# A change to a kernel

A Trainium2 kernel in raw Bass. Each change is traced through the code before it is run; then its result is given, and at the end why.

## The inputs

From the reference program:

~~~python
kernel_name = 'mk_decoder_postln_d2_seqx_r8_69ca25'
~~~

The reference program's inputs, by name, type and shape:

~~~text
x: float32 [4, 256, 256]
ctx_512: float32 [4, 256, 64]
L0_attn_w_q: float32 [256, 2048]
L0_attn_b_q: float32 [2048]
L0_attn_w_k: float32 [256, 2048]
L0_attn_b_k: float32 [2048]
L0_attn_w_v: float32 [256, 2048]
L0_attn_b_v: float32 [2048]
L0_attn_w_o: float32 [2048, 256]
L0_attn_b_o: float32 [256]
L0_xattn_Wq: float32 [64, 64]
L0_xattn_Wk: float32 [64, 64]
L0_xattn_gamma_raw: float32 []
L0_ffn_weight: float32 [256, 256]
L0_ffn_scale: float32 [256]
L0_ffn_expert_masks: float32 [32, 256, 256]
L0_ffn_router_w: float32 [32, 256]
L1_attn_Wq: float32 [256, 2048]
L1_attn_Wk: float32 [256, 512]
L1_attn_Wv: float32 [256, 512]
L1_attn_Wo: float32 [2048, 256]
L1_attn_head_scale: float32 [1, 16, 1, 1]
L1_xattn_W_k: float32 [64, 64]
L1_xattn_b_k: float32 [64]
L1_xattn_ln_gamma: float32 [256]
L1_xattn_ln_beta: float32 [256]
L1_ffn_w_router: float32 [256, 16]
L1_ffn_we1: float32 [16, 256, 128]
L1_ffn_we3: float32 [16, 256, 128]
L1_ffn_we2: float32 [16, 128, 256]
L1_ffn_ws1: float32 [256, 512]
L1_ffn_ws3: float32 [256, 512]
L1_ffn_ws2: float32 [512, 256]
~~~

## The kernel

This version passes the check below. Parts that the changes do not touch are left out, as marked.

~~~python
import concourse.bass as bass
from concourse import mybir
from contextlib import ExitStack
F32 = mybir.dt.float32
F32R = mybir.dt.float32r
BF16 = mybir.dt.bfloat16
ALU = mybir.AluOpType
ACT = mybir.ActivationFunctionType
AX = mybir.AxisListType
P = 128
B, T, D = 4, 256, 256
NT = B * T // P
KC = D // P
NTOK = B * T
HALF = NTOK // 2
BANK = 512
HEADS, DH = 16, 128
GROUP = 4
GROUPS = HEADS // GROUP
SCALE = DH ** -0.5
DC = 64
# ... lines 22 to 27 left out
HALF_TILES = (range(0, NT // 2), range(NT // 2, NT))
class Count:
    def __init__(self, sem):
        self.sem, self.base, self.n = sem, 0, 0
    def inc(self, instruction):
        instruction.then_inc(self.sem, 1)
        self.n += 1
        return self.base + self.n
    def enter(self, i, per_turn):
        self.entry, self.per_turn = self.base + self.n, per_turn
        self.base, self.n = self.entry + i * per_turn, 0
    def leave(self, turns):
        assert self.n == self.per_turn, (self.n, self.per_turn)
        self.base, self.n = self.entry + turns * self.per_turn, 0
    @property
    def now(self):
        return self.base + self.n
def f32(ap):
    return ap.bitcast(F32)
class Chip:
    pass
def decoder(nc, a, out, upto=99):
    with ExitStack() as ctx:
        c = Chip()
        c.nc, c.a, c.out = nc, a, out
        c.sem = lambda name: ctx.enter_context(nc.semaphore(name))
        sb = lambda name, shape, dt=F32: ctx.enter_context(nc.sbuf_tensor(name, shape, dt))
        c.banks = [ctx.enter_context(nc.psum_tensor(f"bank{i}", [P, BANK], F32)) for i in range(8)]
        c.x = sb("x", [P, NT, D])
        c.xt_hi, c.xt_lo = sb("xt_hi", [P, KC, NTOK], F32R), sb("xt_lo", [P, KC, NTOK], F32R)
# ... lines 58 to 64 left out
        c.bias_t = sb("bias_t", [P, 3 * HEADS])
        c.rt_hi, c.rt_lo = sb("rt_hi", [P, KC, EXPERTS0], F32R), sb("rt_lo", [P, KC, EXPERTS0], F32R)
        c.tern = sb("tern", [P, KC, D], BF16)
        c.rows = sb("rows", [P, 5, D])
# ... lines 69 to 83 stand in the diff
    nc = c.nc
    s = c.sem("s_dump")
    with nc.Block() as block:
        @block.sync
        def _(sp):
            sp.dma_start(c.out.rearrange("b (t p) d -> p (b t) d", p=P), c.x[:]).then_inc(s, 16)
            sp.wait_ge(s, 16)
def mm3(nc, out, l_hi, l_lo, r_hi, r_lo, start, stop):
    nc.tensor.matmul(out, l_hi, r_hi, start=start, stop=False)
# ... lines 93 to 99 stand in the diff
        ctx_nat = sb("ctx_nat", [P, NT, DC])
        ctxt_hi, ctxt_lo = sb("ctxt_hi", [DC, NTOK], F32R), sb("ctxt_lo", [DC, NTOK], F32R)
        w_nat = sb("w_nat", [DC, 3, DC])
# ... lines 103 to 113 left out
        s_x, s_ctx, s_w, s_const, s_bias, s_rows = (c.sem(f"su_{n}") for n in ("x", "ctx", "w", "const", "bias", "rows"))
        s_tr = c.sem("su_tr")
        s_hi = c.sem("su_hi")
        s_lo = c.sem("su_lo")
        s_pool = c.sem("su_pool")
        bank = c.banks
        with nc.Block() as block:
# ... lines 121 to 126 stand in the diff
                sp.dma_start(w_nat[:, 2], a["L1_xattn_W_k"]).then_inc(s_w, 16)
# ... lines 128 to 134 stand in the diff
                sp.dma_start(g_raw[:], a["L0_xattn_gamma_raw"].partition_broadcast(P)).then_inc(s_bias, 16)
                sp.dma_start(c.rows[:, ROW_BK, 0:DC], a["L1_xattn_b_k"].partition_broadcast(P)).then_inc(s_rows, 16)
                sp.dma_start(c.rows[:, ROW_BK, DC:P], a["L1_xattn_b_k"].partition_broadcast(P)).then_inc(s_rows, 16)
                for r, n in ((ROW_BO, "L0_attn_b_o"), (ROW_SCALE, "L0_ffn_scale"), (ROW_GAMMA, "L1_xattn_ln_gamma"), (ROW_BETA, "L1_xattn_ln_beta")):
                    sp.dma_start(c.rows[:, r], a[n].partition_broadcast(P)).then_inc(s_rows, 16)
            @block.tensor
            def _(pe):
# ... lines 142 to 155 left out
                pe.wait_ge(s_x, 16)
# ... lines 157 to 162 left out
                for i in range(3):
                    for h in range(2):
# ... lines 165 to 169 left out
                        mm3(nc, b[:], w_hi, w_lo, ctxt_hi[:, cols], ctxt_lo[:, cols], True, True).then_inc(s_tr, 1)
# ... lines 171 to 185 left out
            def _(act):
                hi = Count(s_hi)
# ... lines 188 to 205 left out
                for i in range(3):
                    for h in range(2):
# ... lines 208 to 210 left out
                        dst = (qt_hi, kt_hi, c.kvt_hi)[i][:, h * HALF:(h + 1) * HALF]
# ... lines 212 to 215 left out
                for h in range(2):
                    act.wait_ge(s_lo, 15 + h)
                    hi.inc(nc.scalar.activation(c.kv_hi[:, 4 * h:4 * h + 4], kv[:, 4 * h:4 * h + 4], ACT.Copy))
                for b in range(B):
                    act.wait_ge(s_tr, 16 + b)
                    src = bank[(7, 0, 1, 2)[b]][:].rearrange("p (h n) -> p h n", h=2)
                    nc.scalar.activation(c.sim[:, 2 * b:2 * b + 2], src, ACT.Copy, scale=1.0 / 16)
# ... lines 223 to 230 stand in the diff
                    cols = slice(h * HALF, (h + 1) * HALF)
                    lo.inc(nc.vector.tensor_tensor(ctxt_lo[:, cols], bank[h][0:DC], f32(ctxt_hi[:, cols]), ALU.subtract))
                dve.wait_ge(s_hi, 3)
                small = bank[2][0:DC, 0:3 * DC].rearrange("k (i n) -> k i n", i=3)
                nc.vector.tensor_tensor(wt_lo[:, :, 0], small, f32(wt_hi[:, :, 0]), ALU.subtract)
                lo.inc(nc.vector.tensor_tensor(wt_lo[:, :, 1], small, f32(wt_hi[:, :, 1]), ALU.subtract))
# ... lines 237 to 257 left out
                for h in range(2):
                    dve.wait_ge(s_hi, 15 + h)
                    lo.inc(nc.vector.tensor_tensor(c.kv_lo[:, 4 * h:4 * h + 4], kv[:, 4 * h:4 * h + 4], f32(c.kv_hi[:, 4 * h:4 * h + 4]), ALU.subtract))
                dve.wait_ge(s_hi, 8)
                n = lo.inc(nc.vector.tensor_scalar(g_den[:], g_exp[:], 1.0, None, ALU.add))
                dve.wait_ge(s_lo, n)
# ... lines 264 to 272 stand in the diff
                n = own.inc(nc.gpsimd.tensor_scalar(w0[:], w0b[:], -1.0, 12582912.0, ALU.max, ALU.add))
                pool.wait_ge(s_pool, n)
                nc.gpsimd.tensor_scalar(c.tern[:], w0[:], -12582912.0, None, ALU.add)
# ... lines 276 to 293 stand in the diff
    OU = NT // 2
    RING = 3
    first, n = {}, 0
    for h in range(1, GROUP + 1):
        first["proj", h + 1] = n
        n += len(units(h + 1))
# ... lines 300 to 307 left out
    def ring_bank(step, u):
        return c.banks[5 + (BEFORE + first[step] + u) % RING]
    def taken(g, step, u):
# ... lines 311 to 322 stand in the diff
        attended = sb("attended", [DH, NTOK])
        ot_hi, ot_lo = sb("ot_hi", [DH, GROUP, NTOK], F32R), sb("ot_lo", [DH, GROUP, NTOK], F32R)
# ... lines 325 to 341 stand in the diff
        s_ot_hi, s_ot_lo = S("ot_hi"), S("ot_lo")
        s_seen = S("seen")
        s_rope = S("rope")
        s_scores, s_peak, s_exp, s_norm = S("scores"), S("peak"), S("exp"), S("norm")
        s_pt, s_pt_free = S("pt"), S("pt_free")
        s_dve = S("dve")
        def scores_bank(b, q):
            return (0, b * P, P) if q == 0 else (1 + b // 2, (b % 2) * T, T)
        def proj_index(g, h, u):
            return (g + h // GROUP) * PROJ + (PROJ_TO[h % GROUP] + u)
# ... lines 352 to 404 stand in the diff
                        pool.wait_ge(s_taken, taken(g, ("proj", h), u))
                        nc.gpsimd.tensor_tensor(dst, along[:, u % 2], across[:, u % 2], ALU.add).then_inc(s_rope, 1)
                def low(g, h):
                    for half in range(2):
                        pool.wait_ge(s_ot_hi, g * (2 * GROUP) + (2 * h + half + 1))
                        cols = slice(half * HALF, (half + 1) * HALF)
                        nc.gpsimd.tensor_tensor(ot_lo[:, h, cols], attended[:, cols], f32(ot_hi[:, h, cols]), ALU.subtract).then_inc(s_ot_lo, 1)
                def turn(g, more):
# ... lines 413 to 421 left out
                    if more:
                        split_v(g + 1)
                        split_proj(g, 5)
                        rotate(g, 4)
                    low(g, 2)
                    if more:
                        split_o(g)
                        rotate(g, 5)
# ... lines 430 to 445 stand in the diff
                pe.sem_inc(s_proj, PROJ)
                pe.sem_inc(s_v, VU)
                pe.sem_inc(s_o, OU)
                def claim(g, step, u):
                    pe.wait_ge(s_taken, number(g, step, u) + 1)
                    return ring_bank(step, u)
                def proj(g, h):
# ... lines 453 to 459 stand in the diff
                            last = mm3(nc, bank[:], hi[:, k, s:s + DH], lo[:, k, s:s + DH], c.xt_hi[:, k, cols], c.xt_lo[:, k, cols], k == 0, k == KC - 1)
                        last.then_inc(s_proj, 1)
                def values(g):
                    pe.wait_ge(s_split_v, g + 2)
                    per = NT // VU
                    for u in range(VU):
                        bank = claim(g, "v", u)
                        for i in range(per):
# ... lines 468 to 474 stand in the diff
                    if rope:
                        pe.wait_ge(s_rope, proj_index(g, h, len(units(h))))
                    elif h > 1:
                        pe.wait_ge(s_taken, taken(g, ("proj", h), len(units(h)) - 1))
                    else:
                        pe.wait_ge(s_taken, taken(g, ("proj", GROUP + 1), len(units(h)) - 1) - U)
                    pe.wait_ge(s_exp, g * (GROUP * NT) + (h + 1) * NT)
                    for q in range(2):
                        for b in range(B):
                            i, at, width = scores_bank(b, q)
# ... lines 485 to 490 left out
                def transposes(g, h):
                    for slot in range(3 * B):
# ... lines 493 to 498 left out
                        i, at, width = scores_bank(b, min(j, 1))
# ... lines 500 to 517 left out
                def output(g):
                    pe.wait_ge(s_split_o, g + 1)
                    pe.wait_ge(s_ot_lo, g * (2 * GROUP) + (2 * GROUP + 2))
                    for u in range(OU):
                        bank = claim(g, "o", u)
# ... lines 523 to 529 stand in the diff
                    pe.wait_ge(s_split_o, g + 1)
                    pe.wait_ge(s_ot_lo, g * (2 * GROUP) + (2 * heads.stop + 2))
                    pe.wait_ge(s_exp, (g + 1) * (GROUP * NT) + NT)
                    if 3 in units:
                        pe.wait_ge(s_pt_free, (g + 1) * (GROUP * 3) + 2)
                    for u in units:
                        if 0 in heads:
                            nc.tensor.matmul(c.banks[u][:], c.ident_bf[:], c.zero[:].broadcast_to([P, BANK]), start=True, stop=False)
# ... lines 538 to 544 stand in the diff
                def turn(g, more):
                    for h in range(1, GROUP + 1):
                        if more or h < GROUP:
                            scores(g, h)
# ... lines 549 to 569 left out
            def _(act):
                act.sem_inc(s_exp, NT)
                act.sem_inc(s_pt_free, 2)
                def exps(g, h):
                    for q in range(2):
                        for b in range(B):
                            i, at, width = scores_bank(b, q)
# ... lines 577 to 581 left out
                def pt(g, h):
                    for i in range(3):
                        act.wait_ge(s_pt, g * (3 * GROUP) + (3 * h + i + 1))
                        nc.scalar.activation(probs_t[:, i * BANK:(i + 1) * BANK], c.banks[3 + (3 * h + i) % 2][:], ACT.Copy).then_inc(s_pt_free, 1)
                def pv(g, h):
                    for half in range(2):
# ... lines 588 to 591 left out
                        dst, src = attended[:, half * HALF:(half + 1) * HALF], ring_bank(("pv", h), half)[:]
# ... lines 593 to 597 left out
                    for half in range(2):
                        act.wait_ge(s_attended, g * (2 * GROUP) + (2 * h + half + 1))
                        cols = slice(half * HALF, (half + 1) * HALF)
                        nc.scalar.activation(ot_hi[:, h, cols], attended[:, cols], ACT.Copy).then_inc(s_ot_hi, 1)
# ... lines 602 to 609 left out
                if rope:
                    act.wait_ge(s_table, 48)
# ... lines 612 to 616 left out
            def _(dve):
                own = Count(s_dve)
                dve.sem_inc(s_taken, RING)
                def proj(g, h, u):
                    n = proj_index(g, h, u)
                    what, half = units(h)[u]
# ... lines 623 to 645 left out
                def peaks(g, h):
                    for i in range(3):
                        dve.wait_ge(s_scores, g * (3 * GROUP) + (3 * h + i + 1))
                        n, rows = rows_of(i)
                        done = own.inc(nc.vector.tensor_reduce(peak[:, n:n + rows], c.banks[i][:].rearrange("p (r k) -> p r k", r=rows), AX.X, ALU.max))
                        dve.wait_ge(s_dve, done)
                        nc.vector.tensor_scalar(neg_peak[:, n:n + rows], peak[:, n:n + rows], -SCALE, None, ALU.mult).then_inc(s_peak, 1)
                def norm(g, h, i):
                    n, rows = rows_of(i)
                    dve.wait_ge(s_exp, g * (GROUP * NT) + ((h + 1) * NT + n + rows))
                    done = own.inc(nc.vector.reciprocal(row_inv[:, h % 2, n:n + rows], row_sum[:, h % 2, n:n + rows]))
                    dve.wait_ge(s_dve, done)
                    width = BANK // rows
                    for r in range(rows):
                        part = probs[h % 2][:, i, r * width:(r + 1) * width]
# ... lines 661 to 675 left out
                def threshold(tile, begin, end):
# ... lines 677 to 680 left out
                    for op in range(begin, end):
                        r = op // 2
                        dve.drain()
# ... lines 684 to 717 left out
                if rope:
                    dve.wait_ge(s_table, 48)
# ... lines 720 to 739 left out
class Norm:
    def __init__(self, c, name, sb):
        self.c, self.nc = c, c.nc
        self.stats, self.mv = sb(f"{name}_stats", [P, NT, 6]), sb(f"{name}_mv", [P, NT, 2])
        self.shifted, self.rstd = sb(f"{name}_shifted", [P, NT]), sb(f"{name}_rstd", [P, NT])
        self.s_var, self.s_eps, self.s_rstd = (c.sem(f"{name}_{n}") for n in ("var", "eps", "rstd"))
    def moments(self, dve, tiles, half):
        for t in HALF_TILES[half]:
            self.nc.vector.bn_stats(self.stats[:, t], tiles(t))
        dve.drain()
# ... lines 750 to 752 left out
    def root(self, pool, half, eps=EPS):
        part = slice(HALF_TILES[half].start, HALF_TILES[half].stop)
        pool.wait_ge(self.s_var, half + 1)
        self.nc.gpsimd.tensor_scalar(self.shifted[:, part], self.mv[:, part, 1], eps, None, ALU.add).then_inc(self.s_eps, 1)
        pool.wait_ge(self.s_eps, half + 1)
        self.nc.gpsimd.tensor_tensor(self.rstd[:, part], self.shifted[:, part], self.c.half_neg[:, part], ALU.pow).then_inc(self.s_rstd, 1)
# ... lines 759 to 763 left out
    def apply(self, dve, half, s_done):
        self.wait(dve, half)
        for t in HALF_TILES[half]:
            x = self.c.x[:, t]
            self.nc.vector.tensor_scalar(x, x, self.mv[:, t, 0:1], self.rstd[:, t:t + 1], ALU.subtract, ALU.mult).then_inc(s_done, 1)
class Transposed:
    def __init__(self, c, name):
        self.c, self.nc = c, c.nc
        self.s_tr, self.s_hi, self.s_lo = (c.sem(f"{name}_{n}") for n in ("tr", "hi", "lo"))
        self.order = [(h, k) for h in range(2) for k in range(KC)]
# ... lines 774 to 779 left out
    def act(self, act):
        for n, (h, k) in enumerate(self.order):
            act.wait_ge(self.s_tr, n + 1)
            self.nc.scalar.activation(self.c.xt_hi[:, k, h * HALF:(h + 1) * HALF], self.c.banks[4 + n][:], ACT.Copy).then_inc(self.s_hi, 1)
    def dve(self, dve):
        for n, (h, k) in enumerate(self.order):
            dve.wait_ge(self.s_hi, n + 1)
            cols = slice(h * HALF, (h + 1) * HALF)
            self.nc.vector.tensor_tensor(self.c.xt_lo[:, k, cols], self.c.banks[4 + n][:], f32(self.c.xt_hi[:, k, cols]), ALU.subtract).then_inc(self.s_lo, 1)
    def wait(self, pe, half=1):
        pe.wait_ge(self.s_lo, KC * (half + 1))
def route(c, out, w_hi, w_lo, experts):
    for t in range(NT):
        cols = slice(t * P, (t + 1) * P)
# ... lines 794 to 800 stand in the diff
    with ExitStack() as ctx:
        sb = lambda name, shape, dt=F32: ctx.enter_context(nc.sbuf_tensor(f"b_{name}", shape, dt))
        norm1, norm2, norm3 = (Norm(c, f"b_norm{i}", sb) for i in (1, 2, 3))
        turned2, turned3 = Transposed(c, "b_turned2"), Transposed(c, "b_turned3")
        gate_in = sb("gate_in", [P, NT, T])
        kept, mixed = sb("kept", [P, NT, T]), sb("mixed", [P, NT, T])
        quarter = sb("quarter", [P, 1])
# ... lines 808 to 811 left out
        raw = [sb(f"raw{i}", [P, 2, KC, D]) for i in range(2)]
# ... lines 813 to 815 left out
        S = lambda name: c.sem(f"b_{name}")
        s_numbers, s_raw = S("numbers"), [S(f"raw{i}") for i in range(2)]
# ... lines 818 to 820 left out
        s_masked, s_turned, s_w = S("masked"), S("turned"), S("w")
        s_out, s_used = S("out"), S("used")
        def raw_of(pair):
            masks = a["L0_ffn_expert_masks"].rearrange("(n e) (k p) i -> n p e k i", e=2, p=P)
            return masks[bass.ds(pair, 1)].rearrange("n p e k i -> p (n e) k i")
        with nc.Block() as block:
            @block.sync
            def _(sp):
                sp.dma_start(numbers[:], a["numbers"]).then_inc(s_numbers, 16)
                def load(i, j):
                    pair = i * 2 + j
                    sp.wait_ge(s_masked, pair + 1)
                    for e in range(2):
                        sp.dma_start(raw[j][:, e], a["L0_ffn_expert_masks"][bass.ds(pair * 2 + e, 1)].rearrange("n (k p) i -> p (n k) i", p=P)).then_inc(s_raw[j], 16)
                with sp.Fori(0, PAIRS // 2) as i:
                    load(i, 0)
                    load(i, 1)
            @block.gpsimd
            def _(pool):
# ... lines 840 to 845 left out
                def mask(i, j):
                    pair = i * 2 + j
                    pool.wait_ge(s_raw[j], i * 32 + 32)
                    pool.wait_ge(s_turned, pair + 1)
                    wide = c.tern[:].unsqueeze(1).broadcast_to([P, 2, KC, D])
                    nc.gpsimd.tensor_tensor(masked[j][:], raw[j][:], wide, ALU.mult).then_inc(s_masked, 1)
                with pool.Fori(0, PAIRS // 2) as i:
                    mask(i, 0)
                    mask(i, 1)
                norm3.roots(pool)
            @block.tensor
            def _(pe):
                pe.sem_inc(s_turned, 2)
                pe.sem_inc(s_out, 2 * NT)
                for b in range(B):
# ... lines 861 to 868 left out
                route(c, c.banks[0], c.rt_hi, c.rt_lo, EXPERTS0).then_inc(s_logits, 1)
# ... lines 870 to 904 left out
            def _(act):
# ... lines 906 to 910 left out
                def weights(i, j):
# ... lines 912 to 914 left out
                    nc.scalar.activation(w[j][:].rearrange("p k n -> p (k n)"), c.banks[6 + j][:].bitcast(BF16), ACT.Copy).then_inc(s_w, 1)
# ... lines 916 to 920 left out
            def _(dve):
# ... lines 922 to 925 left out
                dve.drain()
# ... lines 927 to 936 left out
                dve.drain()
                nc.vector.tensor_scalar(mixed[:], mixed[:], quarter[:], None, ALU.mult).then_inc(s_mixed, 1)
                for half in range(2):
                    norm1.apply(dve, half, s_norm1)
                dve.drain()
                for t in range(NT):
                    nc.vector.scalar_tensor_tensor(c.x[:, t], c.x[:, t], c.one_less[:], mixed[:, t], ALU.mult, ALU.add)
                dve.drain()
# ... lines 945 to 953 left out
                dve.drain()
                nc.vector.tensor_tensor(above[:], logits, wide(top), ALU.subtract).then_inc(s_above, 1)
                dve.drain()
                nc.vector.tensor_scalar(found[:], above[:], 0.0, -float(EXPERTS0), ALU.is_ge, ALU.mult)
                dve.wait_ge(s_numbers, 16)
                dve.drain()
                nc.vector.tensor_tensor(found[:], found[:], numbers[:], ALU.add)
                dve.drain()
                nc.vector.tensor_reduce(first[:], found[:], AX.X, ALU.min)
                dve.drain()
                nc.vector.tensor_scalar(first[:], first[:], float(EXPERTS0), None, ALU.add)
                dve.drain()
# ... lines 966 to 968 left out
                dve.drain()
                nc.vector.reciprocal(weight[:], total[:])
                dve.drain()
                nc.vector.tensor_tensor(gate[:], chosen[:], wide(weight), ALU.mult)
                dve.wait_ge(s_acc0, 1)
                dve.drain()
# ... lines 975 to 985 left out
                dve.drain()
                nc.vector.tensor_tensor(acc[0][:], acc[0][:], acc[1][:], ALU.add)
                dve.drain()
                nc.vector.tensor_tensor(acc[0][:], acc[0][:], c.rows[:, ROW_SCALE].unsqueeze(1).broadcast_to([P, NT, D]), ALU.mult)
                dve.drain()
                nc.vector.tensor_tensor(c.x[:], c.x[:], acc[0][:], ALU.add)
                dve.drain()
                for half in range(2):
                    norm3.moments(dve, lambda t: c.x[:, t], half)
# ... lines 995 to 1001 stand in the diff
    with ExitStack() as ctx:
        sb = lambda name, shape, dt=F32: ctx.enter_context(nc.sbuf_tensor(f"d_{name}", shape, dt))
        norm4, norm_s, norm5, norm6 = (Norm(c, f"d_norm{i}", sb) for i in "4s56")
        turned4, turned5 = Transposed(c, "d_turned4"), Transposed(c, "d_turned5")
        ot_hi, ot_lo = sb("ot_hi", [DC, NTOK], F32R), sb("ot_lo", [DC, NTOK], F32R)
# ... lines 1007 to 1014 left out
        raw = [sb(f"raw{i}", [P, 3, D]) for i in range(2)]
        w_hi, w_lo = ([sb(f"w_{n}{i}", [P, 3, D], F32R) for i in range(2)] for n in ("hi", "lo"))
        silu, act_full = sb("silu", [P, 2, HALF]), [sb(f"h{i}", [HID, NTOK]) for i in range(2)]
        h_hi, h_lo = ([sb(f"h_{n}{i}", [HID, NTOK], F32R) for i in range(2)] for n in ("hi", "lo"))
        S = lambda name: c.sem(f"d_{name}")
# ... lines 1020 to 1025 left out
        s_split_up, s_split_down, s_pool = S("split_up"), S("split_down"), S("pool")
        s_up, s_silu, s_h, s_h_hi, s_h_lo = S("up"), S("silu"), S("h"), S("h_hi"), S("h_lo")
        s_out, s_used, s_norm6, s_store = S("out"), S("used"), S("norm6"), S("store")
        with nc.Block() as block:
            @block.sync
            def _(sp):
                sp.dma_start(wr[:], a["L1_ffn_w_router"].rearrange("(k p) e -> p k e", p=P)).then_inc(s_wr, 16)
                def load(j, done, first, third, second):
                    sp.wait_ge(s_split_up, done)
                    sp.dma_start(raw[j][:, 0].rearrange("p (k n) -> p k n", k=KC), first).then_inc(s_raw_up[j], 16)
                    sp.dma_start(raw[j][:, 1].rearrange("p (k n) -> p k n", k=KC), third).then_inc(s_raw_up[j], 16)
                    sp.wait_ge(s_split_down, done)
                    sp.dma_start(raw[j][:, 2], second).then_inc(s_raw_down[j], 16)
                with sp.Fori(0, EXPERTS1 // 2) as i:
                    for j in range(2):
                        one = bass.ds(i * 2 + j, 1)
# ... lines 1042 to 1051 left out
            def _(pool):
                own = Count(s_pool)
# ... lines 1054 to 1059 left out
                def split(j, part, done):
                    width = part.stop - part.start
                    n = own.inc(nc.gpsimd.tensor_tensor(w_hi[j][:, part], raw[j][:, part], c.one[:].unsqueeze(1).broadcast_to([P, width, D]), ALU.mult))
                    pool.wait_ge(s_pool, n)
                    nc.gpsimd.tensor_tensor(w_lo[j][:, part], raw[j][:, part], f32(w_hi[j][:, part]), ALU.subtract).then_inc(done, 1)
# ... lines 1065 to 1072 left out
                def low(i, j):
                    for half in range(2):
                        pool.wait_ge(s_h_hi, i * 4 + (2 * j + half + 1))
                        cols = slice(half * HALF, (half + 1) * HALF)
                        nc.gpsimd.tensor_tensor(h_lo[j][:, cols], act_full[j][:, cols], f32(h_hi[j][:, cols]), ALU.subtract).then_inc(s_h_lo, 1)
# ... lines 1078 to 1093 left out
            def _(pe):
# ... lines 1095 to 1119 left out
                route(c, c.banks[4], wr_hi, wr_lo, EXPERTS1).then_inc(s_logits, 1)
# ... lines 1121 to 1152 left out
            def _(act):
# ... lines 1154 to 1156 left out
                for h in range(2):
                    act.wait_ge(s_ot, h + 1)
                    nc.scalar.activation(ot_hi[:, h * HALF:(h + 1) * HALF], c.banks[h][0:DC], ACT.Copy).then_inc(s_ot_hi, 1)
# ... lines 1160 to 1165 left out
                def hidden(i, j):
                    for half in range(2):
                        act.wait_ge(s_up, i * 8 + (8 + 4 * j + 2 * half + 1))
                        act.wait_ge(s_h, i * 4 + (2 * j + half + 1))
                        nc.scalar.activation(silu[:, half], c.banks[2 * half][:], ACT.Silu).then_inc(s_silu, 1)
# ... lines 1171 to 1178 left out
            def _(dve):
# ... lines 1180 to 1185 left out
                nc.vector.tensor_tensor(wr_lo[:], wr[:], f32(wr_hi[:]), ALU.subtract).then_inc(s_wr_lo, 1)
# ... lines 1187 to 1189 left out
                for h in range(2):
                    dve.wait_ge(s_ot_hi, h + 1)
                    cols = slice(h * HALF, (h + 1) * HALF)
                    nc.vector.tensor_tensor(ot_lo[:, cols], c.banks[h][0:DC], f32(ot_hi[:, cols]), ALU.subtract).then_inc(s_ot_lo, 1)
                tile = lambda t: c.banks[(2, 3, 0, 1)[t // 2]][:, (t % 2) * T:(t % 2 + 1) * T]
                for half in range(2):
                    dve.wait_ge(s_sim, (half + 1) * B // 2)
                    norm_s.moments(dve, tile, half)
                    dve.drain()
# ... lines 1199 to 1201 left out
                for half in range(2):
                    part = slice(HALF_TILES[half].start, HALF_TILES[half].stop)
                    norm_s.wait(dve, half)
                    dve.drain()
                    for t in HALF_TILES[half]:
                        nc.vector.scalar_tensor_tensor(scores[:, t], scores[:, t], norm_s.rstd[:, t:t + 1], c.rows[:, ROW_BETA], ALU.mult, ALU.add)
                    dve.drain()
                    nc.vector.tensor_reduce(peak[:, part], scores[:, part], AX.X, ALU.max)
                    dve.drain()
                    nc.vector.tensor_scalar(peak[:, part], peak[:, part], -1.0, None, ALU.mult).then_inc(s_peak, 1)
                for half in range(2):
                    part = slice(HALF_TILES[half].start, HALF_TILES[half].stop)
                    dve.wait_ge(s_exp, HALF_TILES[half].stop)
                    nc.vector.reciprocal(row_inv[:, part], row_sum[:, part])
                    dve.drain()
                    for t in HALF_TILES[half]:
                        nc.vector.scalar_tensor_tensor(c.x[:, t], probs[:, t], row_inv[:, t:t + 1], c.x[:, t], ALU.mult, ALU.add)
                    dve.drain()
# ... lines 1220 to 1226 left out
                dve.drain()
                for t in range(NT):
                    nc.vector.max(best[:, t], logits[:, t])
                dve.drain()
                nc.vector.tensor_tensor(above[:], logits[:], wide(best[:, :, 0:1]), ALU.subtract).then_inc(s_above, 1)
                nc.vector.memset(best[:, :, TOPK:], 3e38)
                dve.drain()
                for t in range(NT):
                    nc.vector.match_replace(others[:, t], best[:, t], logits[:, t], -3e38)
                dve.drain()
                nc.vector.tensor_tensor(more[:], logits[:], others[:], ALU.is_gt)
                dve.wait_ge(s_likely, 1)
                dve.drain()
                nc.vector.tensor_tensor(likely[:], likely[:], more[:], ALU.mult)
                dve.drain()
                nc.vector.tensor_reduce(total[:], likely[:], AX.X, ALU.add)
                nc.vector.memset(gate[:, :, EXPERTS1:], 1.0 / (TOPK + 1))
                dve.drain()
                nc.vector.reciprocal(weight[:], total[:])
                dve.drain()
                nc.vector.tensor_scalar(weight[:], weight[:], TOPK / (TOPK + 1), None, ALU.mult)
                dve.drain()
                nc.vector.tensor_tensor(gate[:, :, 0:EXPERTS1], likely[:], wide(weight[:].unsqueeze(2)), ALU.mult)
                dve.drain()
                flat = gate[:].rearrange("p t e -> p (t e)")
                def hidden(i, j):
                    for half in range(2):
# ... lines 1254 to 1256 left out
                        nc.vector.tensor_tensor(act_full[j][:, cols], silu[:, half], c.banks[2 * half + 1][:], ALU.mult).then_inc(s_h, 1)
# ... lines 1258 to 1283 left out
def constants():
# ... lines 1285 to 1287 left out
    cos, sin = np.cos(angle).astype(np.float32), np.sin(angle).astype(np.float32)
# ... lines 1289 to 1312 left out
~~~

## The check

Each version is built for the chip and then run in the instruction-level simulator with its race detector on. The run must end, and the outputs must be finite and agree with the reference within bounds. A version can fail by a data race, a semaphore race, a deadlock, NaN or inf, wrong values, a read of memory that it has not written, or a refusal by the build. The simulator fills memory that was never written with NaN and refuses most reads of bytes that still belong to an earlier tile. The race detector takes semaphore waits and drains, with what follows from them, as order. Queue order serves between TensorE's matmuls and transposes, except in the row-tile case below; on another engine it does not order a compute instruction's write after an earlier compute instruction's read, whatever the distance. It also counts as data races, when nothing orders them, two engines on one PSUM bank and 32-partition quadrant, reads included; two matmuls from different row tiles of one tiling mode into one bank and quadrant; and two Pool instructions in which different Q7 cores both read or both write the same 16 partitions, the cores being counted from each operand's start partition. A wait on an engine's compute instruction covers its earlier compute instructions. Most reads of SBUF or PSUM bytes last written under another tensor's name are refused, padding included.

## Change 1, to the kernel above

~~~diff
--- before.py
+++ after.py
@@ -69,15 +69,18 @@
         c.gamma, c.one_less = sb("gamma", [P, 1]), sb("one_less", [P, 1])
         c.zero = sb("zero", [P, 1], BF16)
         c.half_neg, c.one = sb("half_neg", [P, NT]), sb("one", [P, 1])
-        setup(c)
-        if upto >= 1:
-            attention(c, 0)
-        if upto >= 2:
-            graph_and_masked_experts(c, upto)
-        if upto >= 5:
-            attention(c, 1)
+        c.quarter = sb("quarter", [P, 1])
+        with AttentionWeights(c, 0) as weights:
+            setup(c, weights)
+            if upto >= 1:
+                attention(c, 0, weights)
+        with AttentionWeights(c, 1) as weights:
+            if upto >= 2:
+                graph_and_masked_experts(c, weights)
+            if upto >= 5:
+                attention(c, 1, weights)
         if upto >= 6:
-            cross_and_experts(c, upto)
+            cross_and_experts(c)
         if upto < 99:
             dump(c)
 def dump(c):
@@ -93,7 +96,7 @@
     nc.tensor.matmul(out, l_hi, r_lo, start=False, stop=False)
     return nc.tensor.matmul(out, l_lo, r_hi, start=False, stop=stop)
 ROW_BO, ROW_SCALE, ROW_GAMMA, ROW_BETA, ROW_BK = range(5)
-def setup(c):
+def setup(c, weights):
     nc, a = c.nc, c.a
     with ExitStack() as ctx:
         sb = lambda name, shape, dt=F32: ctx.enter_context(nc.sbuf_tensor(name, shape, dt))
@@ -121,6 +124,7 @@
             @block.sync
             def _(sp):
                 sp.dma_start(c.ident[:], a["ident"]).then_inc(s_const, 16)
+                sp.dma_start(c.x[:], a["x"].rearrange("b (t p) d -> p (b t) d", p=P)).then_inc(s_x, 16)
                 sp.dma_start(ctx_nat[:], a["ctx_512"].rearrange("b (t p) d -> p (b t) d", p=P)).then_inc(s_ctx, 16)
                 sp.dma_start(w_nat[:, 0], a["L0_xattn_Wq"]).then_inc(s_w, 16)
                 sp.dma_start(w_nat[:, 1], a["L0_xattn_Wk"]).then_inc(s_w, 16)
@@ -128,7 +132,7 @@
                 sp.dma_start(r_nat[:], a["L0_ffn_router_w"]).then_inc(s_w, 16)
                 for i, n in enumerate(("b_q", "b_k", "b_v")):
                     sp.dma_start(bias_nat[i * HEADS:(i + 1) * HEADS], a[f"L0_attn_{n}"].rearrange("(h d) -> h d", d=DH)).then_inc(s_w, 16)
-                sp.dma_start(c.x[:], a["x"].rearrange("b (t p) d -> p (b t) d", p=P)).then_inc(s_x, 16)
+                weights.first_loads(sp)
                 sp.dma_start(causal_f[:], a["causal"]).then_inc(s_bias, 16)
                 sp.dma_start(w0[:], a["L0_ffn_weight"].rearrange("(c p) i -> p c i", p=P)).then_inc(s_bias, 16)
                 sp.dma_start(bk_col[:], a["L1_xattn_b_k"].rearrange("(d o) -> d o", o=1)).then_inc(s_bias, 16)
@@ -223,8 +227,6 @@
             @block.vector
             def _(dve):
                 lo = Count(s_lo)
-                nc.vector.memset(c.half_neg[:], -0.5)
-                nc.vector.memset(c.one[:], 1.0)
                 nc.vector.memset(c.zero[:], 0.0)
                 for h in range(2):
                     dve.wait_ge(s_hi, h + 1)
@@ -264,9 +266,14 @@
                 n = lo.inc(nc.vector.reciprocal(c.gamma[:], g_den[:]))
                 dve.wait_ge(s_lo, n)
                 lo.inc(nc.vector.tensor_scalar(c.one_less[:], c.gamma[:], -1.0, 2.0, ALU.mult, ALU.add))
+                nc.vector.tensor_scalar(c.quarter[:], c.gamma[:], 0.25, None, ALU.mult)
             @block.gpsimd
             def _(pool):
                 own = Count(s_pool)
+                nc.gpsimd.memset(c.half_neg[:], -0.5)
+                nc.gpsimd.memset(c.one[:], 1.0)
+                pool.drain()
+                weights.first_splits(pool)
                 pool.wait_ge(s_bias, 64)
                 n = own.inc(nc.gpsimd.tensor_scalar(w0b[:], w0[:], 2.0, 1.0, ALU.mult, ALU.min))
                 pool.wait_ge(s_pool, n)
@@ -276,18 +283,77 @@
                 pool.wait_ge(s_rows, 6 * 16)
                 pool.wait_ge(s_tr, 7)
                 nc.gpsimd.tensor_tensor(c.x[:], c.x[:], c.rows[:, ROW_BO].unsqueeze(1).broadcast_to([P, NT, D]), ALU.add)
-def attention(c, layer):
+class AttentionWeights:
+    def __init__(self, c, layer):
+        self.c, self.layer, self.rope = c, layer, layer == 1
+        names = [f"L0_attn_w_{n}" for n in "qkvo"] if not self.rope else [f"L1_attn_W{n}" for n in "qkvo"]
+        self.dram = {n: c.a[name].rearrange("(k p) n -> p k n", p=P) for n, name in zip("qkv", names)}
+        self.dram["o"] = c.a[names[3]].rearrange("(h d) n -> d h n", d=DH)
+        self.KVC = DH if self.rope else GROUP * DH
+        self.KH = self.KVC // DH
+        self.width = {"q": GROUP * DH, "k": self.KVC, "v": self.KVC, "o": GROUP}
+    def __enter__(self):
+        self.memory = ExitStack()
+        sb = lambda name, shape, dt=F32: self.memory.enter_context(self.c.nc.sbuf_tensor(f"a{self.layer}_{name}", shape, dt))
+        S = lambda name: self.c.sem(f"a{self.layer}_{name}")
+        shape = {n: [P, KC, self.width[n]] for n in "qkv"} | {"o": [DH, GROUP, D]}
+        self.raw = {n: sb(f"raw_{n}", shape[n]) for n in "qkvo"}
+        self.hi = {n: sb(f"w{n}_hi", shape[n], F32R) for n in "qkvo"}
+        self.lo = {n: sb(f"w{n}_lo", shape[n], F32R) for n in "qkvo"}
+        self.s_raw = {n: S(f"raw_{n}") for n in "qkvo"}
+        self.s_split_proj, self.s_split_v, self.s_split_o = S("split_proj"), S("split_v"), S("split_o")
+        self.own = Count(S("pool"))
+        if self.rope:
+            self.cos, self.sin, self.scale_row = sb("cos", [P, T]), sb("sin", [P, T]), sb("scale_row", [P, HEADS])
+            self.s_table = S("table")
+        return self
+    def __exit__(self, *error):
+        self.memory.close()
+    def units(self, h):
+        if self.rope and h % GROUP:
+            return [("q", 0), ("q", 1)]
+        return [("k", 0), ("k", 1), ("q", 0), ("q", 1)]
+    def load(self, sp, n, g):
+        width = self.width[n]
+        part = self.dram[n][:, bass.ds(g * width, width)] if n == "o" else self.dram[n][:, :, bass.ds(g * width, width)]
+        sp.dma_start(self.raw[n][:], part).then_inc(self.s_raw[n], 16)
+    def first_loads(self, sp):
+        for n in "kqvo":
+            self.load(sp, n, 0)
+        if self.rope:
+            a = self.c.a
+            sp.dma_start(self.cos[:], a["cos"]).then_inc(self.s_table, 16)
+            sp.dma_start(self.sin[:], a["sin"]).then_inc(self.s_table, 16)
+            sp.dma_start(self.scale_row[:], a["L1_attn_head_scale"].rearrange("a h b c -> (a h b c)").partition_broadcast(P)).then_inc(self.s_table, 16)
+    def split(self, pool, parts, done):
+        nc = self.c.nc
+        for hi, lo, raw in parts:
+            n = self.own.inc(nc.gpsimd.tensor_tensor(hi, raw, self.c.one[:].unsqueeze(1).broadcast_to(list(raw.shape)), ALU.mult))
+        pool.wait_ge(self.own.sem, n)
+        for hi, lo, raw in parts:
+            last = nc.gpsimd.tensor_tensor(lo, raw, f32(hi), ALU.subtract)
+        last.then_inc(done, 1)
+    def split_proj(self, pool, g, h):
+        parts = []
+        for n, heads in (("k", self.KH), ("q", GROUP)):
+            if (n, 0) in self.units(h):
+                pool.wait_ge(self.s_raw[n], (g + h // GROUP) * 16 + 16)
+                s = slice((h % heads) * DH, (h % heads + 1) * DH)
+                parts.append((self.hi[n][:, :, s], self.lo[n][:, :, s], self.raw[n][:, :, s]))
+        self.split(pool, parts, self.s_split_proj)
+    def split_all(self, pool, n, g, done):
+        pool.wait_ge(self.s_raw[n], g * 16 + 16)
+        self.split(pool, [(self.hi[n][:], self.lo[n][:], self.raw[n][:])], done)
+    def first_splits(self, pool):
+        for h in range(GROUP, GROUP + 2):
+            self.split_proj(pool, -1, h)
+        self.split_all(pool, "v", 0, self.s_split_v)
+        self.split_proj(pool, -1, GROUP + 2)
+def attention(c, layer, weights):
     nc, a = c.nc, c.a
     rope = layer == 1
-    names = [f"L0_attn_w_{n}" for n in "qkvo"] if not rope else [f"L1_attn_W{n}" for n in "qkvo"]
-    w_q, w_k, w_v = (a[n].rearrange("(k p) n -> p k n", p=P) for n in names[:3])
-    w_o = a[names[3]].rearrange("(h d) n -> d h n", d=DH)
-    KVC = DH if rope else GROUP * DH
-    KH = KVC // DH
-    def units(h):
-        if rope and h % GROUP:
-            return [("q", 0), ("q", 1)]
-        return [("k", 0), ("k", 1), ("q", 0), ("q", 1)]
+    KVC, KH, units = weights.KVC, weights.KH, weights.units
+    s_raw, s_split_proj, s_split_v, s_split_o = weights.s_raw, weights.s_split_proj, weights.s_split_v, weights.s_split_o
     PROJ_TO = [sum(len(units(i)) for i in range(h)) for h in range(GROUP + 1)]
     PROJ = PROJ_TO[-1]
     VU = 2 if rope else NT
@@ -311,12 +377,6 @@
         return number(g, step, u) + (RING + 1)
     with ExitStack() as ctx:
         sb = lambda name, shape, dt=F32: ctx.enter_context(nc.sbuf_tensor(f"a{layer}_{name}", shape, dt))
-        raw_q, raw_k, raw_v = sb("raw_q", [P, KC, GROUP * DH]), sb("raw_k", [P, KC, KVC]), sb("raw_v", [P, KC, KVC])
-        raw_o = sb("raw_o", [DH, GROUP, D])
-        wq_hi, wq_lo = sb("wq_hi", [P, KC, GROUP * DH], F32R), sb("wq_lo", [P, KC, GROUP * DH], F32R)
-        wk_hi, wk_lo = sb("wk_hi", [P, KC, KVC], F32R), sb("wk_lo", [P, KC, KVC], F32R)
-        wv_hi, wv_lo = sb("wv_hi", [P, KC, KVC], F32R), sb("wv_lo", [P, KC, KVC], F32R)
-        wo_hi, wo_lo = sb("wo_hi", [DH, GROUP, D], F32R), sb("wo_lo", [DH, GROUP, D], F32R)
         queries, keys, vals = sb("queries", [DH, NTOK]), sb("keys", [DH, NTOK]), sb("vals", [P, NT, KVC])
         probs = [sb(f"probs{i}", [P, 3, BANK]) for i in range(2)]
         probs_t = sb("probs_t", [P, 3 * BANK])
@@ -325,17 +385,12 @@
         peak, neg_peak = sb("peak", [P, NT]), sb("neg_peak", [P, NT])
         row_sum, row_inv = sb("row_sum", [P, 2, NT]), sb("row_inv", [P, 2, NT])
         if rope:
-            cos, sin = sb("cos", [P, T]), sb("sin", [P, T])
-            scale_row = sb("scale_row", [P, HEADS])
+            cos, sin, scale_row, s_table = weights.cos, weights.sin, weights.scale_row, weights.s_table
             along, across = (sb(n, [P, 2, HALF]) for n in ("along", "across"))
         else:
             work = [sb(f"work{i}", [P, T]) for i in range(2)]
             top8 = sb("top8", [P, 8])
         S = lambda name: c.sem(f"a{layer}_{name}")
-        s_raw = {n: S(f"raw_{n}") for n in "qkvo"}
-        s_table = S("table")
-        s_split_proj, s_split_v, s_split_o = S("split_proj"), S("split_v"), S("split_o")
-        s_pool = S("pool")
         s_proj, s_v, s_pv, s_o = S("proj"), S("v"), S("pv"), S("o")
         s_taken = S("taken")
         s_attended = S("attended")
@@ -352,53 +407,26 @@
         with nc.Block() as block:
             @block.sync
             def _(sp):
-                def load(n, dst, src, g):
-                    width = {"q": GROUP * DH, "k": KVC, "v": KVC, "o": GROUP}[n]
-                    part = src[:, bass.ds(g * GROUP, GROUP)] if n == "o" else src[:, :, bass.ds(g * width, width)]
-                    sp.dma_start(dst[:], part).then_inc(s_raw[n], 16)
-                for n, dst, src in (("q", raw_q, w_q), ("k", raw_k, w_k), ("v", raw_v, w_v), ("o", raw_o, w_o)):
-                    load(n, dst, src, 0)
-                if rope:
-                    sp.dma_start(cos[:], a["cos"]).then_inc(s_table, 16)
-                    sp.dma_start(sin[:], a["sin"]).then_inc(s_table, 16)
-                    sp.dma_start(scale_row[:], a["L1_attn_head_scale"].rearrange("a h b c -> (a h b c)").partition_broadcast(P)).then_inc(s_table, 16)
                 with sp.Fori(0, GROUPS - 1) as g:
                     sp.wait_ge(s_split_v, g + 1)
-                    load("v", raw_v, w_v, g + 1)
+                    weights.load(sp, "v", g + 1)
                     sp.wait_ge(s_split_proj, g * GROUP + GROUP)
-                    load("q", raw_q, w_q, g + 1)
-                    load("k", raw_k, w_k, g + 1)
+                    weights.load(sp, "q", g + 1)
+                    weights.load(sp, "k", g + 1)
                     sp.wait_ge(s_split_o, g + 1)
-                    load("o", raw_o, w_o, g + 1)
+                    weights.load(sp, "o", g + 1)
             @block.gpsimd
             def _(pool):
-                own = Count(s_pool)
                 pool.sem_inc(s_ot_lo, 2)
-                def split(parts, done):
-                    for hi, lo, raw in parts:
-                        n = own.inc(nc.gpsimd.tensor_tensor(hi, raw, c.one[:].unsqueeze(1).broadcast_to(list(raw.shape)), ALU.mult))
-                    pool.wait_ge(s_pool, n)
-                    for hi, lo, raw in parts:
-                        last = nc.gpsimd.tensor_tensor(lo, raw, f32(hi), ALU.subtract)
-                    last.then_inc(done, 1)
                 def split_proj(g, h):
-                    pool.wait_ge(s_raw["q"], (g + h // GROUP) * 16 + 16)
                     pool.wait_ge(s_proj, proj_index(g, h, len(units(h))))
-                    s = slice((h % GROUP) * DH, (h % GROUP + 1) * DH)
-                    parts = [(wq_hi[:, :, s], wq_lo[:, :, s], raw_q[:, :, s])]
-                    if ("k", 0) in units(h):
-                        pool.wait_ge(s_raw["k"], (g + h // GROUP) * 16 + 16)
-                        s = slice((h % KH) * DH, (h % KH + 1) * DH)
-                        parts.append((wk_hi[:, :, s], wk_lo[:, :, s], raw_k[:, :, s]))
-                    split(parts, s_split_proj)
+                    weights.split_proj(pool, g, h)
                 def split_v(g):
-                    pool.wait_ge(s_raw["v"], g * 16 + 16)
                     pool.wait_ge(s_v, g * VU + VU)
-                    split([(wv_hi[:], wv_lo[:], raw_v[:])], s_split_v)
+                    weights.split_all(pool, "v", g, s_split_v)
                 def split_o(g):
-                    pool.wait_ge(s_raw["o"], g * 16 + 16)
                     pool.wait_ge(s_o, g * OU + OU)
-                    split([(wo_hi[:], wo_lo[:], raw_o[:])], s_split_o)
+                    weights.split_all(pool, "o", g, s_split_o)
                 def rotate(g, h):
                     for u, (what, half) in enumerate(units(h) if rope else ()):
                         dst = (queries if what == "q" else keys)[:, half * HALF:(half + 1) * HALF]
@@ -430,16 +458,12 @@
                     low(g, 3)
                     if more:
                         split_proj(g, 6)
-                split_proj(-1, 4)
-                split_proj(-1, 5)
                 rotate(-1, 4)
-                split_v(0)
                 rotate(-1, 5)
-                split_proj(-1, 6)
                 with pool.Fori(0, GROUPS - 1) as g:
-                    own.enter(g, GROUP + KH + 2)
+                    weights.own.enter(g, GROUP + KH + 2)
                     turn(g, True)
-                own.leave(GROUPS - 1)
+                weights.own.leave(GROUPS - 1)
                 turn(GROUPS - 1, False)
             @block.tensor
             def _(pe):
@@ -453,7 +477,7 @@
                     pe.wait_ge(s_split_proj, g * GROUP + (h + 1))
                     for u, (what, half) in enumerate(units(h)):
                         bank = claim(g, ("proj", h), u)
-                        hi, lo = (wq_hi, wq_lo) if what == "q" else (wk_hi, wk_lo)
+                        hi, lo = weights.hi[what], weights.lo[what]
                         s = (h % (GROUP if what == "q" else KH)) * DH
                         cols = slice(half * HALF, (half + 1) * HALF)
                         for k in range(KC):
@@ -468,7 +492,7 @@
                             t = u * per + i
                             cols = slice(t * P, (t + 1) * P)
                             for k in range(KC):
-                                last = mm3(nc, bank[:, i * KVC:(i + 1) * KVC], c.xt_hi[:, k, cols], c.xt_lo[:, k, cols], wv_hi[:, k], wv_lo[:, k],
+                                last = mm3(nc, bank[:, i * KVC:(i + 1) * KVC], c.xt_hi[:, k, cols], c.xt_lo[:, k, cols], weights.hi["v"][:, k], weights.lo["v"][:, k],
                                            k == 0, k == KC - 1)
                         last.then_inc(s_v, 1)
                 def scores(g, h):
@@ -523,7 +547,7 @@
                         for i in range(2):
                             cols = slice((2 * u + i) * P, (2 * u + i + 1) * P)
                             for h in range(GROUP):
-                                last = mm3(nc, bank[:, i * D:(i + 1) * D], ot_hi[:, h, cols], ot_lo[:, h, cols], wo_hi[:, h], wo_lo[:, h],
+                                last = mm3(nc, bank[:, i * D:(i + 1) * D], ot_hi[:, h, cols], ot_lo[:, h, cols], weights.hi["o"][:, h], weights.lo["o"][:, h],
                                            h == 0, h == GROUP - 1)
                         last.then_inc(s_o, 1)
                 def last_output(g, units, heads):
@@ -538,7 +562,7 @@
                         for i in range(2):
                             cols = slice((2 * u + i) * P, (2 * u + i + 1) * P)
                             for h in heads:
-                                last = mm3(nc, c.banks[u][:, i * D:(i + 1) * D], ot_hi[:, h, cols], ot_lo[:, h, cols], wo_hi[:, h], wo_lo[:, h],
+                                last = mm3(nc, c.banks[u][:, i * D:(i + 1) * D], ot_hi[:, h, cols], ot_lo[:, h, cols], weights.hi["o"][:, h], weights.lo["o"][:, h],
                                            False, i == 1 and h == GROUP - 1)
                         if GROUP - 1 in heads:
                             last.then_inc(s_o, 1)
@@ -794,7 +818,7 @@
         for k in range(KC):
             last = mm3(c.nc, out[:, t * experts:(t + 1) * experts], c.xt_hi[:, k, cols], c.xt_lo[:, k, cols], w_hi[:, k], w_lo[:, k], k == 0, k == KC - 1)
     return last
-def graph_and_masked_experts(c, upto):
+def graph_and_masked_experts(c, weights):
     nc, a = c.nc, c.a
     PAIRS = EXPERTS0 // 2
     RING = 4
@@ -995,7 +1019,7 @@
                 for half in range(2):
                     norm3.apply(dve, half, s_norm3)
                 turned3.dve(dve)
-def cross_and_experts(c, upto):
+def cross_and_experts(c):
     nc, a = c.nc, c.a
     PIECES = EXPERTS1 + SHARED
     OUT = NT // 2
~~~

### Trace

1. The hunks, in order.
   - Hunk 1: new `c.quarter` [P,1]. `AttentionWeights(c, 0)` spans `setup` and `attention(c, 0)`; `AttentionWeights(c, 1)` spans `graph_and_masked_experts` and `attention(c, 1)`. `upto` leaves two calls.
   - Hunk 2: `setup(c, weights)`.
   - Hunks 3 and 4: the `c.x` load (`s_x`) moves to second place, and `weights.first_loads(sp)` is added.
   - Hunk 5: the vector memsets of `c.half_neg` and `c.one` go.
   - Hunk 6: the vector engine writes `c.quarter`. Pool takes the two memsets, a drain and `weights.first_splits(pool)`.
   - Hunk 7: class `AttentionWeights` holds raw, hi and lo for q, k, v, o, the semaphores `s_raw`, `s_split_*`, `pool`, `table`, and the methods.
   - Hunks 8 to 10: `attention` drops its own weight buffers, its first loads, and its first splits 4, 5, v, 6. The count becomes `weights.own`.
   - Hunks 11 to 14: PE operands come from `weights.hi` and `weights.lo`.
   - Hunks 15 and 16: signatures of `graph_and_masked_experts(c, weights)` and `cross_and_experts(c)`.

2. `c.quarter`. The `c.gamma` reciprocal is followed by `dve.wait_ge(s_lo, n)`, then the `c.one_less` op reads gamma, and so does the new op. Both are reads after the wait, and the outputs are different tensors. The graph phase still uses its own `quarter = sb("quarter", [P, 1])` under the prefix `b_`, so the names do not clash. This closes with the wait.

3. The `c.x` load keeps its single `s_x` increment of 16, and `pe.wait_ge(s_x, 16)` still meets it. The final Pool add on `c.x` keeps its waits `s_rows` 96 (2 + 4 DMAs of 16) and `s_tr` 7. Nothing depends on the position in the queue.

4. `c.one` on Pool. Could `first_splits` read it too soon? `pool.drain()` stands between the memsets and the first read, and the check counts drains as order. `tensor_tensor` on Pool touches SBUF only, which is legal. The printed vector lines of setup use neither constant; lines 237 to 257 are left out. Later blocks, such as `Norm.root` with `half_neg`, come after the setup block.

5. `first_loads` for layer 0. For n in "kqvo", `load(sp, n, 0)` puts 16 on each `s_raw[n]`. The width is 512 for q, k, v, giving [P,2,512], and GROUP = 4 for o, giving [DH,4,D]. These match the raw shapes.

6. `first_splits` for layer 0.
   - h=4: `(g + h // GROUP) * 16 + 16` with g=-1 is 16, met by the load. Slice 0:128 of k and q. `own` goes to 2, and the wait is for 2.
   - h=5: slice 128:256, `own` goes to 4.
   - v: wait for 16, `own` goes to 5.
   - h=6: slice 256:384, `own` goes to 7.
   - `s_split_proj` ends at 3 and `s_split_v` at 1.
   
   The `hi` writes are complete before the `lo` ops read them, because `n` is the count of the last one and a wait on it covers the earlier ones. No instruction uses these buffers at the time, so dropping the waits on `s_proj` and `s_v` costs nothing here.

7. Layer 0 attention. In the loop, `own.enter(g, GROUP + KH + 2)` expects 4+4+2 = 10 increments. The four projections give 4 q and 4 k, and v and o give 2: 10. The entry base is now 7, the count that setup left. `first_splits` has already put 3 on `s_split_proj`, and `proj` for g=-1, h=4 waits for -4+5 = 1. The sync loop at g=0 waits for `s_split_v` 1, which is met, and reloads v only after its split. `load("o")` waits for `s_split_o` 1, which comes from `split_o(0)` in the first turn, whose raw wait is 16 from setup. Layer 0 closes.

8. Space. Layer 0 weights take 12 × 4096 B = 48 KiB and now live beside setup's buffers. Layer 1 takes 12 (q) + 3 (k) + 3 (v) + 12 (o) KiB, plus 2 KiB of tables and 64 B, about 32 KiB, beside the graph phase. Persistent lines 58 to 64 and phase buffers are left out, so no total can be formed. Attention itself keeps the same sum as before plus 4 B. No refusal is shown by the printed lines.

9. Lifetimes. `self.memory` is opened before the phases' own stacks and closed after them, so nesting is last in, first out. The semaphores come from the outer stack. Whether an omitted body line still names `upto` cannot be seen.

10. Layer 1. Who calls `first_loads` and `first_splits` here? In the diff, only the signature of `graph_and_masked_experts` changes. The hunk headers read 794 to 818 and 995 to 1019, an offset of 24 at both ends, so the body between the two hunks neither gained nor lost a net line. Omitted lines are by statement untouched, and the old body had no `AttentionWeights` object to call. The printed sync block starts with `sp.dma_start(numbers[:], a["numbers"])` and then loads masks only. Its Pool block runs `mask` and then `norm3.roots(pool)`. Neither touches the weights.

11. Does `attention(c, 1, weights)` make up for it? Hunk 10 removed the initial load loop, the `s_table` DMAs and the splits `split_proj(-1, 4)`, `split_proj(-1, 5)`, `split_v(0)`, `split_proj(-1, 6)`. After `pool.sem_inc(s_ot_lo, 2)`, the remaining prologue on Pool is only `rotate(-1, 4)` and `rotate(-1, 5)`. So at entry `s_raw` = 0 for all four, `s_table` = 0, `s_split_proj` = 0 and `s_split_v` = 0.

12. Each engine in the layer 1 block.
   - Sync: `sp.wait_ge(s_split_v, g + 1)` with g=0 needs 1. The increment would come from `split_v`, which is first reached in Pool's turn 0 after the rotates.
   - PE: `pe.wait_ge(s_split_proj, g * GROUP + (h + 1))` for the opening projection, g=-1, h=4, needs 1 and has 0.
   - Vector: `dve.wait_ge(s_table, 48)` has 0, and no DMA will ever add to it.
   - Activation: `act.wait_ge(s_table, 48)` is the same.
   - Pool: `rotate(-1, 4)` reaches `pool.wait_ge(s_taken, taken(g, ("proj", h), u))`. `s_taken` starts at RING = 3, raised by the vector engine, and `number` + 4 is at least 4 for the first unit, so it needs a vector evacuation of a projection that never happens.
   
   All five queues stand still.

13. Could a read of unwritten memory come before the standstill? The weight buffers and `cos`/`sin` are read only behind these waits in the printed lines, so no NaN read or stale-bytes read is reached first. Since the `s_table` increments exist nowhere, the stop holds on every schedule. The loop counts still balance at build (rope: 4+1+2 = 7 per turn, `own` starting at 0), so the assertion in `leave` does not fire.

14. Weighing. Setup and layer 0 look sound: the riskiest new access there, `c.one` read by Pool, is closed by `pool.drain()`. Layer 1 lost its first loads, tables and first splits, and the graph phase that received `weights` never uses it. This is certain on every schedule. Lesser risks are space or a leftover `upto` in omitted code, neither of them shown. The forecast is a hang when layer 1's attention begins.

Verdict before the run: it deadlocks (chance of passing: 3 in 100).

### Result

The version deadlocked.

~~~text
DeadlockException: Deadlock detected!
simulate(): machine quiescent with 11 timeline(s) still parked — deadlock:
  The program has branches, so an instruction said to be still to come may never run.
  Core 0: DVE is stuck at I-5342 (EventSemaphore, just before kernel.py:655): a1_table (Sem143) is 0 and must be >= 48. Nothing found on this core adds to it.
  Core 0: ACT is stuck at I-5025 (EventSemaphore, just before kernel.py:604): a1_table (Sem143) is 0 and must be >= 48. Nothing found on this core adds to it.
  Core 0: SP is stuck at I-7214 (FusedRegOps, just before kernel.py:319): a1_split_v (Sem140) is 0 and must be >= 1. PL I-3920 (TensorTensor, kernel.py:334) would add 1, but comes 41 instructions after I-3821, where PL is stuck.
  Core 0: PE is stuck at I-4032 (EventSemaphore, just before kernel.py:95): a1_split_proj (Sem139) is 0 and must be >= 1. PL I-3853 (TensorTensor, kernel.py:334) would add 1, but comes 12 instructions after I-3821, where PL is stuck; 4 more instructions would add to it.
  Core 0: P
~~~

## Trying a fix

Steps 10 to 12 found it: `a1_table` (48), `a1_split_v` (1) and `a1_split_proj` (1) stand at 0. The message is cut at Pool. The graph phase must call `first_loads` and `first_splits`; splitting after the mask loop holds up no mask.

~~~diff
--- before.py
+++ after.py
@@ -852,4 +852,5 @@
             def _(sp):
                 sp.dma_start(numbers[:], a["numbers"]).then_inc(s_numbers, 16)
+                weights.first_loads(sp)
                 def load(i, j):
                     pair = i * 2 + j
@@ -877,4 +878,5 @@
                     mask(i, 0)
                     mask(i, 1)
+                weights.first_splits(pool)
                 norm3.roots(pool)
             @block.tensor
~~~

The loads supply 16 on each `s_raw` and 48 on `s_table`; the splits leave `s_split_proj` at 3, `s_split_v` at 1 and `own` at 5. They wait only for those loads and Pool's own results, so no new cycle forms. The buffers were already allocated in the version that ran, so space is unchanged. What remains is a fault in layer 1 or later that the deadlock hid, such as a race over reused memory; this is the smaller risk. Chance of passing: 88 in 100.

The patched version passed the check.

The run confirms that layer 1 now ends with agreeing outputs, though not on a chip. The patch cures the fault: the missing loads and splits are issued. Its two calls were tested together, so neither is proven alone. The splits stand after the mask loop and ahead of `norm3.roots(pool)`. The "must" above is too strong: the graph phase is not the only place for the calls, since the code before the change issued these loads and splits from `attention` itself. `c.quarter` remains unfinished: the printed graph phase multiplies `mixed` by its own `quarter`.

## Why change 1 failed

The deciding rule comes from the code and the message: a wait whose only increments are uncalled, or lie behind the stuck instruction, never ends. Before the change, `attention` issued its own opening loads and splits for either layer, so no caller could leave them out.

A chip would hang too: the Trainium skill, "Debugging Trainium Hangs", names unsatisfiable semaphore waits as a cause (not run).

The trace in hindsight. The forecast before the first run was right, and steps 10 to 12 decided it.

Step 1 is false in its hunk numbers. "Hunks 8 to 10" should be 8 to 11, since `weights.own` enters in hunk 11. "Hunks 11 to 14: PE operands" should be 12 to 15, and "Hunks 15 and 16" should be 16 and 17.

Step 11 is false in "Hunk 10 removed the initial load loop, the `s_table` DMAs and the splits": the four opening split calls go in hunk 11.

Step 12's Pool wait on `s_taken` is in `rotate`, whose wait line is printed, but its figure of at least 4 rests on `number`, whose body is left out. Steps 8 and 9 left space and a stray `upto` open. The failing build already reached simulation and layer 1, so neither stopped it, and the patched version ran to the end.

To carry over. When a change splits a block's prologue into methods of a shared object, list every caller for each instance, and check that each wait left in the block still has an increment that some engine reaches before it stalls.
